# A change to a kernel

A Trainium2 kernel in raw Bass. Each change is traced through the code before it is run; then its result is given, and at the end why.

## The inputs

From the reference program:

~~~python
kernel_name = 'mk_conv_preact_d1_conv_nhwc384_839e98'
_drawn_inputs = setup_inputs
def setup_inputs(seed: int = 0):
    np.random.seed(seed)
    _w = jnp.asarray
    def _rec_inputs():
        import jax
        import jax.numpy as jnp
        _gk = jax.random.key(seed)
        x = -0.000357 + 1 * jax.random.normal(jax.random.fold_in(_gk, 1), (16, 56, 56, 384), jnp.float32)
        return x
    x = _rec_inputs()
    def _L0_conv_setup():
        import jax, jax.numpy as jnp
        import numpy as np
        WS = 7
        HEADS = 12
        HEAD_DIM = 32
        EMBED = 384
        SHIFTED = True
        DISP = WS // 2
        N = WS * WS
        NEG = float('-inf')
        def _shift_masks():
            ul = np.zeros((N, N), np.float32)
            ul[-DISP * WS:, :-DISP * WS] = NEG
            ul[:-DISP * WS, -DISP * WS:] = NEG
            lr = np.zeros((WS, WS, WS, WS), np.float32)
            lr[:, -DISP:, :, :-DISP] = NEG
            lr[:, :-DISP, :, -DISP:] = NEG
            lr = lr.reshape(N, N)
            return (ul, lr)
        def _rel_indices():
            idx = np.array([[x, y] for x in range(WS) for y in range(WS)])
            rel = idx[None, :, :] - idx[:, None, :] + WS - 1
            return rel
        key = jax.random.key(seed)
        k1, k2, k3, k4, k5 = jax.random.split(key, 5)
        B, H, W = (16, 56, 56)
        x = jax.random.normal(k1, (B, H, W, EMBED), jnp.float32)
        w_qkv = jax.random.normal(k2, (3 * HEADS * HEAD_DIM, EMBED), jnp.float32) * 0.02
        pos_emb = jax.random.normal(k3, (2 * WS - 1, 2 * WS - 1), jnp.float32)
        w_out = jax.random.normal(k4, (EMBED, HEADS * HEAD_DIM), jnp.float32) * 0.02
        b_out = jax.random.normal(k5, (EMBED,), jnp.float32) * 0.02
        return {'x': x, 'w_qkv': w_qkv, 'pos_emb': pos_emb, 'w_out': w_out, 'b_out': b_out}
    _L0_conv_all = _L0_conv_setup()
    _L0_conv_in = {k: v for k, v in _L0_conv_all.items() if k in ('w_qkv', 'pos_emb', 'w_out', 'b_out', )}
    del _L0_conv_all
    return {
        "x": x,
        "L0_conv_w_qkv": _L0_conv_in["w_qkv"],
        "L0_conv_pos_emb": _L0_conv_in["pos_emb"],
        "L0_conv_w_out": _L0_conv_in["w_out"],
        "L0_conv_b_out": _L0_conv_in["b_out"],
    }
def setup_inputs(seed=0):
    import zlib
    import numpy as np
    out = dict(_drawn_inputs(seed))
    spreads = {}
    factors = {'L0_conv_b_out': 2.851}
    for name, (base, spread) in spreads.items():
        noise = np.random.default_rng([zlib.crc32(name.encode()), seed]).standard_normal(out[name].shape)
        drawn = base * np.exp(spread * noise) if base else spread * noise
        out[name] = jnp.asarray(drawn.astype(out[name].dtype))
    for name, factor in factors.items():
        out[name] = (out[name] * factor).astype(out[name].dtype)
    return out
~~~

## The kernel

This version passes the check below. Parts that the changes do not touch are left out, as marked.

~~~python
# ... lines 1 to 4 stand in the diff
B, H, W, C = 16, 56, 56, 384
WS, HEADS, HD = 7, 12, 32
DISP = WS // 2
N = WS * WS
NW = W // WS
ROWS = B * (H // WS)
PAIRS = NW // 2
PT = 2 * N
# ... lines 13 to 15 left out
KC = C // 128
GROUPS = 32
GC = C // GROUPS
EPS = 1e-5
TALL = WS - DISP
BIG = 1e30
SP_, SLABS, ST = 112, 4, 7
HALVES = 2 * SLABS
IMG_ROWS = H // WS
LAST = ROWS // 2 - 1
# ... lines 26 to 33 left out
BIAS_ROWS, MASK_ROWS, MAX_ROWS = (0, 64), (49, 50, 51, 125, 126), (52, 113)
# ... lines 35 to 38 left out
def constants():
# ... lines 40 to 43 left out
    for kind in range(2):
# ... lines 45 to 53 left out
    low, right = tok // WS >= TALL, tok % WS >= TALL
# ... lines 55 to 58 left out
    for at in BIAS_ROWS:
# ... lines 60 to 63 left out
    for at in MAX_ROWS:
# ... lines 65 to 70 left out
        for edge in range(2):
# ... lines 72 to 88 left out
    return np.concatenate([t[n] for n, _ in CONSTS], axis=1)
def need(eng, sem, value):
    if isinstance(value, int) and value <= 0:
        return
    eng.wait_ge(sem, value)
FILL = [([("q", 0)], [("k", 0)], [("q", 1)]),
# ... lines 95 to 97 left out
ROW_UNITS = [u for parts in FILL for part in parts for u in part]
STAT_KINDS = ("mean", "var")
FZ_MEAN, FZ_SPREAD, FZ = 6, 8, 21
# ... lines 101 to 125 stand in the diff
    RMAX = bass.bass_isa.ReduceOp.max
    xt = x.rearrange("b h (e s) c -> b (h e) s c", s=SLABS * ST)
    ctx = ExitStack()
    with ctx:
# ... lines 130 to 164 left out
        bc = sb("bc", [128, 4, N], fp32)
        sx = sb("sx", [SP_, 2, ST, C], fp32)
# ... lines 167 to 216 left out
        s_slab = [sem("slab_loaded_first"), sem("slab_loaded_second")]
        s_bn = sem("slab_measured")
        s_fz = sem("statistics_step")
# ... lines 220 to 223 left out
        s_pj = sem("unit_in_psum")
        s_pjr = sem("unit_taken")
# ... lines 226 to 247 left out
        s_out = sem("output_in_psum")
        s_fin = sem("output_made")
        K_LOW, K_HIGH, Q_HIGH, Q_LOW = range(4)
# ... lines 251 to 267 stand in the diff
            dram = dram_[image]
            split = 2 * WS * na
            pieces = []
            if pair < PAIRS - 1:
                c0 = 2 * WS * pair + DISP
                pieces.append((0, split, dram[bass.ds(row_a, na), c0:c0 + 2 * WS, :]))
                pieces.append((split, PT, dram[bass.ds(row_b, nb), c0:c0 + 2 * WS, :]))
            else:
                c0, k = 2 * WS * pair + DISP, 2 * WS - DISP
                pieces.append((0, k * na, dram[bass.ds(row_a, na), c0:W, :].rearrange("r c f -> c r f")))
                pieces.append((k * na, split, dram[bass.ds(row_a, na), 0:DISP, :].rearrange("r c f -> c r f")))
                pieces.append((split, split + k * nb, dram[bass.ds(row_b, nb), c0:W, :].rearrange("r c f -> c r f")))
                pieces.append((split + k * nb, PT, dram[bass.ds(row_b, nb), 0:DISP, :].rearrange("r c f -> c r f")))
            for a, b, d in pieces:
                t = tile_of[a:b]
                if load:
# ... lines 284 to 298 stand in the diff
            sp.dma_start(cst[:, :], const[:, :]).then_inc(s_const, 16)
            sp.dma_start(wnat[:, :, :], w_qkv.rearrange("(a p) c -> p a c", p=128)).then_inc(s_const, 16)
            sp.dma_start(wonat[:, :, :], w_out.rearrange("(a p) c -> p a c", p=128)).then_inc(s_const, 16)
            sp.dma_start(brow[:, :], b_out.rearrange("(a c) -> a c", a=1)).then_inc(s_const, 16)
            def slab(img, s, b):
                sp.dma_start(sx[:, b, :, :], xt[img, :, s * ST:(s + 1) * ST, :]).then_inc(s_slab[b], 16)
            slab(0, 0, 0)
            slab(0, 1, 1)
            sp.wait_ge(s_init, 1)
            row = 2 * WS - 1
            for r in range(WS):
                windows = bass.AP(pos.tensor, r * row, [[1, WS], [row, WS], [1, WS]])
# ... lines 311 to 322 stand in the diff
            sp.wait_ge(s_bn, SLABS - 1)
            slab(1, 0, 0)
            sp.wait_ge(s_bn, SLABS + 1)
            slab(1, 1, 0)
            def reach(sem, value):
                if not (isinstance(value, int) and value <= 0):
                    sp.wait_ge(sem, value)
                    sp.sem_inc(s_reached, 1)
            def stack_row(b, done_units, free):
                reach(s_pjr, done_units)
                reach(s_st, free)
                for part, (kp, qp) in enumerate(((K_HIGH, Q_HIGH), (K_HIGH, Q_LOW), (K_LOW, Q_HIGH))):
                    to = slice(32 * part, 32 * part + 32)
                    for g in range(4):
# ... lines 337 to 372 stand in the diff
        def _(pool):
            nc.gpsimd.memset(bn[:, :], 0.0).then_inc(s_init, 1)
# ... lines 375 to 384 left out
            def x_low(unit, index, slot, b, c, used):
                pool.wait_ge(s_pjr, unit)
                pool.wait_ge(s_xh, index + 1)
# ... lines 388 to 394 stand in the diff
                need(pool, s_store[j], STORES[j % 4] * n)
                nc.gpsimd.tensor_tensor(xb[:, j, :], xs[:, j // 4, j % 4, :], bout[:, :], ALU.add).then_inc(s_xb, 1)
            for c in range(KC):
                x_low(ROW_FIRST - KC + c + 1, c, c % 2, 0, c, 0)
            for c in range(KC):
                x_low(ROW_FIRST + ROW_UNITS.index(("x", c)) + 1, KC + c, (KC + c) % 2, 1, c, 0)
            pool.wait_ge(s_pjr, 14)
            for j in range(3):
                residual(j, 0, j)
            def split_probabilities(t, x_lows):
                pool.wait_ge(s_rb, t + 1)
                pool.wait_ge(s_xb, min(t + 5, 8 * (LAST + 1)) if isinstance(t, int) else t + 5)
                pool.wait_ge(s_xl, x_lows)
                pool.wait_ge(s_ph, t + 1)
# ... lines 409 to 437 stand in the diff
            def high(unit, kind, i, b, p_free, stack_sem, stack_need, bank):
                act.wait_ge(s_pj, unit)
                if kind == "v":
# ... lines 441 to 447 left out
            def x_high(unit, slot, b, c, used):
                act.wait_ge(s_pjr, unit)
                need(act, s_pj, used)
                nc.scalar.activation(xh[:, b, c, :, 0:N], xn[:, slot, :, :], ACT.Copy).then_inc(s_xh, 1)
            act.wait_ge(s_init, 8)
            for c in range(KC):
                x_high(ROW_FIRST - KC + c + 1, c % 2, 0, c, 0)
            u = ROW_FIRST
            for kind, i in ROW_UNITS:
                if kind == "x":
                    x_high(u + 1, (KC + i) % 2, 1, i, 0)
# ... lines 459 to 490 stand in the diff
                nc.scalar.activation(ath[:, :, :], at_out[:, :, 0:PT], ACT.Copy).then_inc(s_ah, 1)
            def shift_rows(t):
# ... lines 493 to 495 left out
            def probabilities(t):
# ... lines 497 to 502 left out
                for w in range(2):
                    rows = slice(w * PAD, (w + 1) * PAD)
                    e = nc.scalar.activation(
                        ph[rows, :, w * PAD:w * PAD + N].rearrange("p (a h) n -> p a h n", a=2),
# ... lines 507 to 516 stand in the diff
            attended_high(end - 2)
            attended_high(end - 1)
        @block.vector
        def _(dve):
# ... lines 521 to 525 left out
            def measure(slab_slot, groups, done, b=0):
                for g in groups:
                    last = nc.vector.bn_stats(st6[:, slab_slot, g, :], sx[:, b, :, g * GC:(g + 1) * GC])
                if done:
                    last.then_inc(s_bn, 1)
            nc.vector.memset(ps_sa[:, :, :], 0.0).then_inc(s_zero, 1)
            dve.wait_ge(s_slab[0], 16)
            measure(0, range(GROUPS), True)
            dve.wait_ge(s_const, 16 * (4 + 2 * WS))
# ... lines 535 to 554 left out
            for w in range(2):
                cols = slice(w * PAD, w * PAD + N)
                for part, at in ((bhi, 0), (blo, 64)):
                    nc.vector.tensor_copy(bt[at:at + N, :, cols],
                                          part[at:at + N, :].unsqueeze(1).broadcast_to([N, 4, N])).then_inc(s_bias, 1)
# ... lines 560 to 566 left out
            for kind in ("w", "o"):
                for c in range(KC):
                    for a in range(3 if kind == "w" else 1):
# ... lines 570 to 572 left out
                        dve.wait_ge(s_pj, u + 1)
                        nc.vector.tensor_scalar(hi_[:, c, cols], ps_pj[u % 2][:, 0:C], s, None, ALU.mult).then_inc(s_cast, 1)
                        dve.wait_ge(s_cast, u + 1)
                        nc.vector.scalar_tensor_tensor(lo_[:, c, cols], ps_pj[u % 2][:, 0:C], s, hi_[:, c, cols],
                                                       ALU.mult, ALU.subtract).then_inc(s_pjr, 1)
                        u += 1
            dve.wait_ge(s_pj, u + 1)
            nc.vector.tensor_tensor(bc[:, :, :], mask_c, ps_pj[u % 2][:, 0:N].unsqueeze(1).broadcast_to([128, 4, N]),
                                    ALU.add).then_inc(s_pjr, 1)
            u += 1
            dve.wait_ge(s_pj, u + 1)
            nc.vector.tensor_copy(bout[:, :], ps_pj[u % 2][0:PT, 0:C]).then_inc(s_pjr, 1)
            u += 1
            def stat_sums():
                nc.vector.tensor_reduce(red1[:, :], st6[:, :, :, 1:5:3].rearrange("p s g e -> p g s e"), AX.XY,
                                        ALU.add).then_inc(s_fz, 1)
                nc.vector.tensor_reduce(red2[:, :], st6[:, :, :, 2:6:3].rearrange("p s g e -> p g s e"), AX.XY,
                                        ALU.add).then_inc(s_fz, 1)
            def stat_mean(unit, bank):
                dve.wait_ge(s_pj, unit)
                nc.vector.tensor_copy(meanb[:, :], ps_pj[bank][:, 0:GROUPS]).then_inc(s_pjr, 1)
            def stat_after_mean(slot, base, i):
                dve.wait_ge(s_fz, base + 2 + i)
# ... lines 596 to 612 left out
                ins.then_inc(s_fz, 1)
            def stat_var(unit, bank):
                dve.wait_ge(s_pj, unit)
                nc.vector.tensor_scalar(varb[:, :], ps_pj[bank][:, 0:GROUPS], EPS, None, ALU.add).then_inc(s_pjr, 1)
                dve.wait_ge(s_pjr, unit)
                nc.vector.tensor_scalar(rs1[:, :].bitcast(i32), varb[:, :].bitcast(i32), 1, None,
                                        ALU.logical_shift_right).then_inc(s_fz, 1)
            def stat_root(slot, base, i):
                v, y = varb[:, :], rs0[:, :]
                dve.wait_ge(s_fz, base + FZ_SPREAD + 1 + i)
# ... lines 623 to 636 left out
                ins.then_inc(s_fz, 1)
            for s in range(1, SLABS):
                dve.wait_ge(s_slab[s % 2], 16 * (s // 2 + 1))
# ... lines 640 to 643 left out
            dve.wait_ge(s_pjr, u + 1)
# ... lines 645 to 650 left out
            dve.wait_ge(s_slab[0], 16 * 3)
            measure(0, range(GROUPS), True)
            dve.wait_ge(s_fz, FZ)
            def x_norm(unit, bank, index, slot, img, c):
                dve.wait_ge(s_pj, unit)
                need(dve, s_xh, index - 1)
                need(dve, s_xl, index - 1)
                nc.vector.tensor_scalar(xn[:, slot, :, :].rearrange("p w n -> p (w n)"), ps_pj[bank][:, 0:RT],
                                        coef[:, img, c:c + 1], coef[:, img, KC + c:KC + c + 1],
                                        ALU.subtract, ALU.mult).then_inc(s_pjr, 1)
            def low(bank, hi, kind, i, b, p_free, stack_sem, stack_need):
                dve.wait_ge(s_hi, hi)
                if kind == "v":
                    need(dve, s_pv, p_free)
                    nc.vector.tensor_tensor(vl[:, b, i, :, :], ps_pj[bank][:, 0:C].rearrange("p (h d) -> p h d", h=HEADS),
                                            vh[:, b, i, :, 0:HD], ALU.subtract).then_inc(s_pjr, 1)
                else:
                    need(dve, stack_sem, stack_need)
                    hp, lp = (K_HIGH, K_LOW) if kind == "k" else (Q_HIGH, Q_LOW)
                    nc.vector.tensor_tensor(qk[:, lp, i, :], ps_pj[bank][:, 0:RT], qk[:, hp, i, :],
                                            ALU.subtract).then_inc(s_pjr, 1)
            for c in range(KC):
                x_norm(u + 1, u % 2, c, c % 2, 0, c)
                u += 1
            h = 0
            for kind, i in ROW_UNITS:
                if kind == "x":
                    x_norm(u + 1, u % 2, KC + i, (KC + i) % 2, 0, i)
                else:
                    low(u % 2, h + 1, kind, i, 0, 0, None, 0)
# ... lines 681 to 704 stand in the diff
            def attended_low(t):
                dve.wait_ge(s_ah, t + 1)
# ... lines 707 to 717 left out
            def max_columns(part):
                at = MAX_ROWS[part]
# ... lines 720 to 740 left out
            def split_probabilities(t):
                dve.wait_ge(s_ph, t + 1)
# ... lines 743 to 768 stand in the diff
                    between(5)
# ... lines 770 to 800 stand in the diff
            normalize(end - 2)
            output(end - 3, 5)
            split_probabilities(end - 1)
            attended_low(end - 2)
            invert(end - 1)
            normalize(end - 1)
            output(end - 2, 6)
            attended_low(end - 1)
            output(end - 1, 7)
        @block.tensor
        def _(pe):
            mm = nc.tensor.matmul
            def bank_free(unit):
                need(pe, s_pjr, unit - 2)
            pe.wait_ge(s_const, 16 * (4 + 2 * WS))
            u = 0
            for kind in ("w", "o"):
                for c in range(KC):
                    for a in range(3 if kind == "w" else 1):
# ... lines 820 to 823 left out
                        m.then_inc(s_pj, 1)
# ... lines 825 to 827 left out
            mm(ps_pj[u % 2][:, 0:N], const_of("flip", N), bs[0:N, :], start=True, stop=True).then_inc(s_pj, 1)
            u += 1
            bank_free(u + 1)
            mm(ps_pj[u % 2][0:PT, 0:C], const_of("ones", 1)[:, 0:PT], brow[:, :], start=True, stop=True).then_inc(s_pj, 1)
            u += 1
            def stat_unit(kind, unit, bank, fz):
                bank_free(unit)
                pe.wait_ge(s_fz, fz)
                mm(ps_pj[bank][:, 0:GROUPS], const_of("mean_of", SP_), (red1 if kind == "mean" else red4)[:, :],
                   start=True, stop=True).then_inc(s_pj, 1)
# ... lines 838 to 840 left out
            def x_unit(unit, bank, b, c, loaded):
                bank_free(unit)
                pe.wait_ge(s_load[b], loaded)
                for p in range(PAIRS):
                    m = nc.tensor.transpose(ps_pj[bank][:, p * PT:(p + 1) * PT], xs[:, b, p, c * 128:(c + 1) * 128],
                                            perm_in[:, 1 if p == PAIRS - 1 else 0, :])
                m.then_inc(s_pj, 1)
            def project_unit(unit, bank, kind, i, b, x_ready):
# ... lines 849 to 861 left out
                m.then_inc(s_pj, 1)
            for c in range(KC):
                x_unit(u + 1, u % 2, 0, c, LOADS)
                u += 1
            for kind, i in ROW_UNITS:
                if kind == "x":
                    x_unit(u + 1, u % 2, 1, i, LOADS)
# ... lines 869 to 882 stand in the diff
                for hi in range(HH):
                    c, g = divmod(hh * HH + hi, 4)
                    for w in range(2):
                        cols = slice((2 * p + w) * N, (2 * p + w + 1) * N)
                        k_, q_ = stack[0:96, b, g, 0, c, cols], stack[0:96, b, g, 1, c, cols]
# ... lines 888 to 895 stand in the diff
                need(pe, s_tc, t)
                for hh in range(2):
                    m = score_blocks(ps_sa, odd, p, hh, False, start=True, stop=True)
                m.then_inc(s_sa, 1)
            def shift_rows(t):
                pe.wait_ge(s_ml, t + 1)
                need(pe, s_tc, t)
# ... lines 903 to 924 stand in the diff
                    mm(out, ph[:, h, :], v, start=True, stop=False, skip_group_check=True)
                    mm(out[:, 0:HD], ph[:, h, :], vl[:, odd, p, h, :], start=False, stop=False, skip_group_check=True)
                    m = mm(out, pl[:, h, :], v, start=False, stop=True, skip_group_check=True)
                m.then_inc(s_pv, 1)
            def transpose_attended(t, k):
                pe.wait_ge(s_av, t + 1)
                need(pe, s_fin, t)
                for c in range(KC):
                    m = nc.tensor.transpose(at_out[:, c, :],
                                            av[:, 4 * c:4 * c + 4, :].rearrange("p h d -> p (h d)"),
                                            perm_out[:, 1 if k % 4 == PAIRS - 1 else 0, :])
                m.then_inc(s_at, 1)
            def project_out(t):
                pe.wait_ge(s_al, t + 1)
                for c in range(KC):
                    for n_, (a, w) in enumerate(((ath, woh), (ath, wol), (atl, woh))):
# ... lines 941 to 981 stand in the diff
def kernel(x, L0_conv_w_qkv, L0_conv_pos_emb, L0_conv_w_out, L0_conv_b_out):
    import concourse.bacc as bacc
    from concourse.bass_utils import run_bass_kernel_spmd
# ... lines 985 to 989 left out
    out = nc.dram_tensor("out", (B, H, W, C), mybir.dt.float32, kind="ExternalOutput").ap()
# ... lines 991 to 993 left out
~~~

## The check

Each version is built for the chip and then run in the instruction-level simulator with its race detector on. The run must end, and the outputs must be finite and agree with the reference within bounds. A version can fail by a data race, a semaphore race, a deadlock, NaN or inf, wrong values, a read of memory that it has not written, or a refusal by the build. The simulator fills memory that was never written with NaN and refuses most reads of bytes that still belong to an earlier tile. The race detector takes semaphore waits and drains, with what follows from them, as order. Queue order serves between TensorE's matmuls and transposes, except in the row-tile case below; on another engine it does not order a compute instruction's write after an earlier compute instruction's read, whatever the distance. It also counts as data races, when nothing orders them, two engines on one PSUM bank and 32-partition quadrant, reads included; two matmuls from different row tiles of one tiling mode into one bank and quadrant; and two Pool instructions in which different Q7 cores both read or both write the same 16 partitions, the cores being counted from each operand's start partition. A wait on an engine's compute instruction covers its earlier compute instructions. Most reads of SBUF or PSUM bytes last written under another tensor's name are refused, padding included.

## Change 1, to the kernel above

~~~diff
--- before.py
+++ after.py
@@ -1,4 +1,5 @@
 from contextlib import ExitStack
+from dataclasses import dataclass
 import numpy as np
 import concourse.bass as bass
 from concourse import mybir
@@ -101,25 +102,57 @@
 MEAN_STEPS, ROOT_STEPS = FZ_SPREAD - 2, FZ - FZ_SPREAD - 1
 BS_MADE, SC_MADE = 13, 17
 BN_AT = [13, 9, 5, 5, 0, 0, 0, 0]
-def step_units(k):
+PARTS = IMG_ROWS // 2
+STAT_PART = PARTS - 2
+@dataclass(frozen=True)
+class Tick:
+    image: object
+    part: int
+    @property
+    def n(self):
+        return self.image * PARTS + self.part
+    @property
+    def known(self):
+        return isinstance(self.image, int)
+    @property
+    def first(self):
+        return self.known and self.n == 0
+    @property
+    def last(self):
+        return self.known and self.n == LAST
+    @property
+    def measures(self):
+        return not (self.known and self.image == B - 1)
+    @property
+    def finishes(self):
+        return self.part == STAT_PART and self.measures
+    @property
+    def back(self):
+        return Tick(self.image, self.part - 1) if self.part else Tick(self.image - 1, PARTS - 1)
+    @property
+    def ahead_image(self):
+        return self.image + (self.part + 1) // PARTS
+def step_units(tk, k):
     first, second, third = FILL[k % 4]
-    return first, second, [("mean", 0)] * (k == 4) + [("var", 0)] * (k == 5) + third
-def all_units(ks):
-    return [u for k in ks for part in step_units(k) for u in part]
-UNITS = len(all_units(range(8)))
+    return first, second, [("mean", 0)] * (k == 4 and tk.finishes) + [("var", 0)] * (k == 5 and tk.finishes) + third
+def units_in(tk, ks=range(8)):
+    return [u for k in ks for part in step_units(tk, k) for u in part]
 PRO_UNITS = 12 + 2 + 2 + 3 + 13
-def unit_at(k, kind, i):
-    return len(all_units(range(k))) + all_units([k]).index((kind, i))
-def x_before(k):
-    return [(k - 1, u, c) for u, c in all_units([k - 1]) if u == "x"] if k else []
-assert not any(u == "x" for u, _ in all_units([7]))
-X_TICK = [next(k for k in range(4) if ("x", c) in all_units([k])) for c in range(KC)]
+IMAGE_UNITS = sum(len(units_in(Tick(0, part))) for part in range(PARTS))
+def units_before(tk):
+    return PRO_UNITS + tk.image * IMAGE_UNITS + sum(len(units_in(Tick(tk.image, part))) for part in range(tk.part))
+def unit_at(tk, k, kind, i):
+    return len(units_in(tk, range(k))) + units_in(tk, [k]).index((kind, i))
+def x_before(tk, k):
+    return [(k - 1, u, c) for u, c in units_in(tk, [k - 1]) if u == "x"] if k else []
+assert not any(u == "x" for u, _ in units_in(Tick(0, 0), [7]))
+X_TICK = [next(k for k in range(4) if ("x", c) in units_in(Tick(0, 0), [k])) for c in range(KC)]
 ROW_FIRST = PRO_UNITS - 13
-def v_unit(n, odd, p):
-    if isinstance(n, int) and n == 0 and odd == 0:
+def v_unit(tk, odd, p):
+    if tk.first and odd == 0:
         return ROW_FIRST + ROW_UNITS.index(("v", p))
-    k = (0 if odd else 4) + (2 if p < 2 else 3)
-    return PRO_UNITS + UNITS * (n if odd else n - 1) + unit_at(k, "v", p)
+    k, by = (0 if odd else 4) + (2 if p < 2 else 3), tk if odd else tk.back
+    return units_before(by) + unit_at(by, k, "v", p)
 def build(nc, x, w_qkv, pos, w_out, b_out, const, y):
     fp32, f16, bf16, i32 = mybir.dt.float32, mybir.dt.float16, mybir.dt.bfloat16, mybir.dt.int32
     ALU, ACT, AX = mybir.AluOpType, mybir.ActivationFunctionType, mybir.AxisListType
@@ -251,17 +284,17 @@
         STACK = 12 * 16
         LOADS = (2 * 3 + 4) * 16
         STORES = [32, 32, 32, 64]
-        def unit_count(n, k, kind, i):
-            return PRO_UNITS + UNITS * n + unit_at(k, kind, i) + 1
-        def hi_index(n, k, kind, i):
-            before = 10 + 20 * n + 10 * (k // 4)
+        def unit_count(tk, k, kind, i):
+            return units_before(tk) + unit_at(tk, k, kind, i) + 1
+        def hi_index(tk, k, kind, i):
+            before = 10 + 20 * tk.n + 10 * (k // 4)
             return before + [u for u in ROW_UNITS if u[0] != "x"].index((kind, i))
-        def x_units(n, k, c):
-            return 6 + 6 * n + 3 * (k // 4) + c
-        def x_free(n, odd):
-            if isinstance(n, int) and n == 0 and not odd:
+        def x_units(tk, k, c):
+            return 6 + 6 * tk.n + 3 * (k // 4) + c
+        def x_free(tk, odd):
+            if tk.first and not odd:
                 return ROW_FIRST + ROW_UNITS.index(("v", PAIRS - 1)) + 1
-            return unit_count(n if odd else n - 1, 3 if odd else 7, "v", PAIRS - 1)
+            return unit_count(tk if odd else tk.back, 3 if odd else 7, "v", PAIRS - 1)
         def move_row(eng, dram_, tile_of, sems, pair, load, at):
             na, nb = TALL, DISP
             image, row_a, row_b = at
@@ -284,15 +317,15 @@
                     eng.dma_start(t, d).then_inc(sems, 16)
                 else:
                     eng.dma_start(d, t).then_inc(sems, 16)
-        def rows_of(n, odd):
-            first = 2 * WS * (n & 3) + WS * odd
-            after = 2 * WS * ((n + 1) & 3) if odd else first + WS
-            return (n >> 2) & (B - 1), first + DISP, after
-        def bias_kind(n, odd, pair):
+        def rows_of(tk, odd):
+            first = 2 * WS * tk.part + WS * odd
+            after = 2 * WS * ((tk.part + 1) % PARTS) if odd else first + WS
+            return tk.image, first + DISP, after
+        def ahead(tk):
+            return Tick(tk.ahead_image, (tk.part + 1) % PARTS)
+        def bias_kind(tk, odd, pair):
             edge = 1 if pair == PAIRS - 1 else 0
-            if not odd:
-                return edge
-            return (((n & 3) + 1) >> 2) * 2 + edge
+            return (2 if odd and tk.part == PARTS - 1 else 0) + edge
         block = ctx.enter_context(nc.Block())
         @block.sync
         def _(sp):
@@ -311,12 +344,12 @@
                 for at in (0, 64):
                     q = at + r * WS
                     sp.dma_start(bn[q:q + WS, :].rearrange("p (r c) -> p r c", r=WS), windows).then_inc(s_const, 16)
-            def load_row(n, odd):
-                at = rows_of(n, odd)
+            def load_row(tk, odd):
+                at = rows_of(tk, odd)
                 for p in range(PAIRS):
                     move_row(sp, x, xs[:, odd, p, :], s_load[odd], p, True, at)
-            load_row(0, 0)
-            load_row(0, 1)
+            load_row(Tick(0, 0), 0)
+            load_row(Tick(0, 0), 1)
             for s in range(2, SLABS):
                 sp.wait_ge(s_bn, s - 1)
                 slab(0, s, s % 2)
@@ -337,36 +370,39 @@
                         sp.dma_start(stack[to, b, g, :, :, :],
                                      qk[32 * g:32 * g + 32, kp:qp + 1:qp - kp, :, :]).then_inc(s_stack[b], 16)
             stack_row(0, ROW_FIRST + ROW_UNITS.index(("k", KC - 1)) + 1, 0)
-            def step(n, first=False, last=False):
+            def step(tk):
+                n = tk.n
                 for k in range(8):
                     odd, p, t = k // 4, k % 4, 8 * n + k
-                    if p == 0 and not last:
+                    if p == 0 and not tk.last:
                         reach(s_xb, 8 * n + 4 * odd + 4)
-                        reach(s_pj, ROW_FIRST + 13 if first and odd else
-                             (ROW_FIRST if first else unit_count(n - 1, 4 * odd + X_TICK[2], "x", 2)))
-                        load_row(n + 1, odd)
-                    if p == 2 and not (last and odd):
-                        stack_row(1 - odd, unit_count(n, 4 * odd + 1, "k", 2), 8 * n + 4 * odd)
-                    if k == 5 and not last:
-                        m = n + 2
+                        reach(s_pj, ROW_FIRST + 13 if tk.first and odd else
+                             (ROW_FIRST if tk.first else unit_count(tk.back, 4 * odd + X_TICK[2], "x", 2)))
+                        load_row(ahead(tk), odd)
+                    if p == 2 and not (tk.last and odd):
+                        stack_row(1 - odd, unit_count(tk, 4 * odd + 1, "k", 2), 8 * n + 4 * odd)
+                    if k == 5 and tk.measures:
                         reach(s_bn, SLABS + 2 + n)
-                        slab_at = (m & 3) * ST
-                        img = ((m >> 2) + 1) & (B - 1)
-                        sp.dma_start(sx[:, 0, :, :], xt[img, :, bass.ds(slab_at, ST), :]).then_inc(s_slab[0], 16)
-                    if not (first and k < 3):
-                        store(t - 3, n, k - 3)
-            def store(t, n, j):
+                        slab_at = ((tk.part + 2) % PARTS) * ST
+                        img = (tk.image + (tk.part + 2) // PARTS + 1) & (B - 1)
+                        sp.dma_start(sx[:, 0, :, :], xt[img, :, slab_at:slab_at + ST, :]).then_inc(s_slab[0], 16)
+                    if not (tk.first and k < 3):
+                        store(t - 3, tk, k - 3)
+            def store(t, tk, j):
                 reach(s_fin, t + 1)
                 if j < 0:
-                    n, j = n - 1, j + 8
-                at = rows_of(n, j // 4)
+                    tk, j = tk.back, j + 8
+                at = rows_of(tk, j // 4)
                 move_row(sp, y, xb[:, j, :], s_store[j], j % 4, False, at)
-            step(0, first=True)
-            with nc.sync.Fori(1, LAST) as n:
-                step(n)
-            step(LAST, last=True)
+            def image(m):
+                for part in range(PARTS):
+                    step(Tick(m, part))
+            image(0)
+            with nc.sync.Fori(1, B - 1) as m:
+                image(m)
+            image(B - 1)
             for j in range(5, 8):
-                store(8 * LAST + j, LAST, j)
+                store(8 * LAST + j, Tick(B - 1, PARTS - 1), j)
             for j in range(8):
                 sp.wait_ge(s_store[j], STORES[j % 4] * (LAST + 1))
         @block.gpsimd
@@ -388,7 +424,7 @@
                 need(pool, s_pj, used)
                 nc.gpsimd.tensor_tensor(xl[:, b, c, :, 0:N], xn[:, slot, :, :], xh[:, b, c, :, 0:N],
                                         ALU.subtract).then_inc(s_xl, 1)
-            def residual(t, n, j, first=False):
+            def residual(t, n, j):
                 if j >= 8:
                     n, j = n + 1, j - 8
                 pool.wait_ge(s_load[j // 4], LOADS * (n + 1))
@@ -409,29 +445,33 @@
                 need(pool, s_pv, t)
                 nc.gpsimd.tensor_tensor(pl[PAD:, :, PAD:PAD + N], pf[PAD:, :, :], ph[PAD:, :, PAD:PAD + N],
                                         ALU.subtract).then_inc(s_pl[1], 1)
-            def x_lows(n, k):
-                for at, kind, c in x_before(k):
+            def x_lows(tk, k):
+                for at, kind, c in x_before(tk, k):
                     odd = at // 4
-                    x_low(unit_count(n, at, kind, c), x_units(n, at, c), (odd + c) % 2, odd, c, x_free(n, odd))
-            def step(n, first=False, last=False):
+                    x_low(unit_count(tk, at, kind, c), x_units(tk, at, c), (odd + c) % 2, odd, c, x_free(tk, odd))
+            def step(tk):
+                n = tk.n
                 for k in range(8):
                     t = 8 * n + k
-                    if not (last and k >= 4):
-                        x_lows(n, k)
-                    if not (last and k + 3 >= 8):
-                        residual(t + 3, n, k + 3, first)
-                    if not (first and k < 1):
-                        split_probabilities(t - 1, n * 6 + 6 + sum(len(x_before(i)) for i in range(min(k + 1, 4) if last else k + 1)))
+                    if not (tk.last and k >= 4):
+                        x_lows(tk, k)
+                    if not (tk.last and k + 3 >= 8):
+                        residual(t + 3, n, k + 3)
+                    if not (tk.first and k < 1):
+                        split_probabilities(t - 1, n * 6 + 6 + sum(len(x_before(tk, i)) for i in range(min(k + 1, 4) if tk.last else k + 1)))
                         pool.wait_ge(s_pl[1], t)
                     pool.wait_ge(s_tc, t + 1)
                     nc.gpsimd.tensor_tensor(
                         rb[:, :, :, :], tq[:, :, :].unsqueeze(2).broadcast_to([128, 2, HH, N]),
                         const_of("own_head").unsqueeze(1).unsqueeze(3).broadcast_to([128, 2, HH, N]),
                         ALU.mult).then_inc(s_rb, 1)
-            step(0, first=True)
-            with nc.gpsimd.Fori(1, LAST) as n:
-                step(n)
-            step(LAST, last=True)
+            def image(m):
+                for part in range(PARTS):
+                    step(Tick(m, part))
+            image(0)
+            with nc.gpsimd.Fori(1, B - 1) as m:
+                image(m)
+            image(B - 1)
             split_probabilities(8 * (LAST + 1) - 1, 6 * LAST + 9)
         @block.scalar
         def _(act):
@@ -459,32 +499,32 @@
                 else:
                     high(u + 1, kind, i, 0, 0, None, 0, u % 2)
                 u += 1
-            def units(n, k, part):
-                base = PRO_UNITS + UNITS * n
+            def units(tk, k, part):
+                base, n = units_before(tk), tk.n
                 odd = k // 4
-                for kind, i in step_units(k)[part]:
-                    j = unit_at(k, kind, i)
+                for kind, i in step_units(tk, k)[part]:
+                    j = unit_at(tk, k, kind, i)
                     if kind not in STAT_KINDS and kind != "x":
                         high(base + j + 1, kind, i, 1 - odd, 8 * n + 4 * odd - 4 + i + 1,
                              s_stack[odd], STACK * (n + 1), j % 2)
-            def x_highs(n, k):
-                for at, kind, c in x_before(k):
+            def x_highs(tk, k):
+                for at, kind, c in x_before(tk, k):
                     odd = at // 4
-                    x_high(unit_count(n, at, kind, c), (odd + c) % 2, odd, c, x_free(n, odd))
-            def step(n, first=False, last=False):
+                    x_high(unit_count(tk, at, kind, c), (odd + c) % 2, odd, c, x_free(tk, odd))
+            def step(tk):
                 for k in range(8):
-                    t = 8 * n + k
-                    if not (first and k < 3):
+                    t = 8 * tk.n + k
+                    if not (tk.first and k < 3):
                         attended_high(t - 3)
-                    if not (last and k >= 4):
-                        units(n, k, 0)
-                        x_highs(n, k)
-                        units(n, k, 1)
-                    if not (first and k < 1):
+                    if not (tk.last and k >= 4):
+                        units(tk, k, 0)
+                        x_highs(tk, k)
+                        units(tk, k, 1)
+                    if not (tk.first and k < 1):
                         probabilities(t - 1)
                     shift_rows(t)
-                    if not (last and k >= 4):
-                        units(n, k, 2)
+                    if not (tk.last and k >= 4):
+                        units(tk, k, 2)
             def attended_high(t):
                 act.wait_ge(s_at, t + 1)
                 need(act, s_out, t)
@@ -507,10 +547,13 @@
                         ps_st[rows, :, 0:HH * N].rearrange("p a (h n) -> p a h n", h=HH), ACT.Exp, scale=sc[rows, 0:1])
                 e.then_inc(s_ph, 1)
             act.wait_ge(s_pre, SC_MADE)
-            step(0, first=True)
-            with nc.scalar.Fori(1, LAST) as n:
-                step(n)
-            step(LAST, last=True)
+            def image(m):
+                for part in range(PARTS):
+                    step(Tick(m, part))
+            image(0)
+            with nc.scalar.Fori(1, B - 1) as m:
+                image(m)
+            image(B - 1)
             end = 8 * (LAST + 1)
             attended_high(end - 3)
             probabilities(end - 1)
@@ -681,24 +724,24 @@
                     h += 1
                 u += 1
             assert u == PRO_UNITS
-            def units(n, k, part, first):
-                base, odd = PRO_UNITS + UNITS * n, k // 4
-                for kind, i in step_units(k)[part]:
-                    j = unit_at(k, kind, i)
+            def units(tk, k, part):
+                base, odd, n = units_before(tk), k // 4, tk.n
+                for kind, i in step_units(tk, k)[part]:
+                    j = unit_at(tk, k, kind, i)
                     if kind == "x":
                         if i == 0:
-                            dve.wait_ge(s_fz, FZ * (n + 1))
-                        x_norm(base + j + 1, j % 2, x_units(n, k, i), (odd + i) % 2, (n + 1) >> 2, i)
+                            dve.wait_ge(s_fz, FZ * (tk.ahead_image + 1))
+                        x_norm(base + j + 1, j % 2, x_units(tk, k, i), (odd + i) % 2, tk.ahead_image, i)
                     elif kind == "mean":
                         stat_mean(base + j + 1, j % 2)
                     elif kind == "var":
                         stat_var(base + j + 1, j % 2)
                     else:
-                        low(j % 2, hi_index(n, k, kind, i) + 1, kind, i, 1 - odd,
+                        low(j % 2, hi_index(tk, k, kind, i) + 1, kind, i, 1 - odd,
                             8 * n + 4 * odd - 4 + i + 1, s_stack[odd], STACK * (n + 1))
-            def logits(t, n, k):
+            def logits(t, tk, k):
                 dve.wait_ge(s_sa, t + 1)
-                bias = bc[:, bias_kind(n, k // 4, k % 4), :]
+                bias = bc[:, bias_kind(tk, k // 4, k % 4), :]
                 nc.vector.tensor_tensor(lg[:, :, :, :], ps_sa[:, :, 0:HH * N].rearrange("p a (h n) -> p a h n", h=HH),
                                         bias.unsqueeze(1).unsqueeze(1).broadcast_to([128, 2, HH, N]),
                                         ALU.add).then_inc(s_lg, 1)
@@ -743,26 +786,26 @@
                 need(dve, s_pv, t)
                 nc.vector.tensor_tensor(pl[0:PAD, :, 0:N], pf[0:PAD, :, :], ph[0:PAD, :, 0:N],
                                         ALU.subtract).then_inc(s_pl[0], 1)
-            def step(n, first=False, last=False):
-                measured = 0
+            def step(tk):
+                measured, n = 0, tk.n
                 steps = iter([(stat_after_mean, i) for i in range(MEAN_STEPS)] + [(stat_root, i) for i in range(ROOT_STEPS)])
                 def between(since=4):
-                    if last or k < since:
+                    if not tk.finishes or k < since:
                         return
                     f, i = next(steps, (None, 0))
                     if f:
                         if f is stat_after_mean and i == 0:
-                            dve.wait_ge(s_pjr, unit_count(n, 4, "mean", 0))
-                        f(((n + 1) >> 2) + 1, FZ * (n + 1), i)
+                            dve.wait_ge(s_pjr, unit_count(tk, 4, "mean", 0))
+                        f(tk.image + 1, FZ * (tk.image + 1), i)
                 for k in range(8):
                     t = 8 * n + k
-                    logits(t, n, k)
+                    logits(t, tk, k)
                     maxima(t, k)
-                    if not (last and k >= 4):
-                        units(n, k, 0, first)
-                    if not (first and k < 3):
+                    if not (tk.last and k >= 4):
+                        units(tk, k, 0)
+                    if not (tk.first and k < 3):
                         attended_low(t - 3)
-                    if not last and k == 4:
+                    if tk.finishes and k == 4:
                         dve.wait_ge(s_bn, SLABS + 2 + n)
                         stat_sums()
                     maxima_by_window(t, k)
@@ -770,31 +813,34 @@
                     maxima_high(t)
                     between(5)
                     maxima_low(t)
-                    if not (first and k < 2):
+                    if not (tk.first and k < 2):
                         invert(t - 2)
-                    if not (first and k < 2):
+                    if not (tk.first and k < 2):
                         normalize(t - 2)
-                    if not (last and k >= 4):
-                        units(n, k, 1, first)
-                    if not last and k == 0:
+                    if not (tk.last and k >= 4):
+                        units(tk, k, 1)
+                    if tk.measures and k == 0:
                         dve.wait_ge(s_slab[0], 16 * (4 + n))
-                    if not last and BN_AT[k]:
-                        measure((n + 1) & 3, range(measured, measured + BN_AT[k]), measured + BN_AT[k] == GROUPS)
+                    if tk.measures and BN_AT[k]:
+                        measure((tk.part + 1) % PARTS, range(measured, measured + BN_AT[k]), measured + BN_AT[k] == GROUPS)
                         measured += BN_AT[k]
                     between(5)
-                    if not (first and k < 3):
+                    if not (tk.first and k < 3):
                         output(t - 3, k - 3)
                     between(5)
-                    if not (first and k < 1):
+                    if not (tk.first and k < 1):
                         split_probabilities(t - 1)
-                    if not (last and k >= 4):
-                        units(n, k, 2, first)
+                    if not (tk.last and k >= 4):
+                        units(tk, k, 2)
                     between()
                     between()
-            step(0, first=True)
-            with nc.vector.Fori(1, LAST) as n:
-                step(n)
-            step(LAST, last=True)
+            def image(m):
+                for part in range(PARTS):
+                    step(Tick(m, part))
+            image(0)
+            with nc.vector.Fori(1, B - 1) as m:
+                image(m)
+            image(B - 1)
             end = 8 * (LAST + 1)
             attended_low(end - 3)
             invert(end - 2)
@@ -869,14 +915,14 @@
                 else:
                     project_unit(u + 1, u % 2, kind, i, 0, KC)
                 u += 1
-            def units(n, k, part, last):
-                base, odd = PRO_UNITS + UNITS * n, k // 4
-                for kind, i in step_units(k)[part]:
-                    j = unit_at(k, kind, i)
+            def units(tk, k, part):
+                base, odd, n = units_before(tk), k // 4, tk.n
+                for kind, i in step_units(tk, k)[part]:
+                    j = unit_at(tk, k, kind, i)
                     if kind == "x":
-                        x_unit(base + j + 1, j % 2, odd, i, LOADS * (n + (1 if last else 2)))
+                        x_unit(base + j + 1, j % 2, odd, i, LOADS * (n + (1 if tk.last else 2)))
                     elif kind in STAT_KINDS:
-                        stat_unit(kind, base + j + 1, j % 2, FZ * (n + 1) + (2 if kind == "mean" else FZ_MEAN))
+                        stat_unit(kind, base + j + 1, j % 2, FZ * (tk.image + 1) + (2 if kind == "mean" else FZ_MEAN))
                     else:
                         project_unit(base + j + 1, j % 2, kind, i, 1 - odd, 6 * n + 6 + 3 * odd)
             def score_blocks(out, b, p, hh, transposed, **flags):
@@ -888,8 +934,8 @@
                         a, r = (k_, q_) if transposed else (q_, k_)
                         m = mm(out[w * PAD:w * PAD + N, hh, hi * N:(hi + 1) * N], a, r, **flags)
                 return m
-            def scores(t, n, k):
-                odd, p = k // 4, k % 4
+            def scores(t, tk, k):
+                odd, p, n = k // 4, k % 4, tk.n
                 if p == 0:
                     pe.wait_ge(s_stack[odd], STACK * (n + 1))
                 need(pe, s_lg, t)
@@ -903,22 +949,22 @@
                 for hh in range(2):
                     m = mm(rows_out[:, hh, :], mt[:, hh, :], eb[:, :], start=True, stop=True)
                 m.then_inc(s_tp, 1)
-            def transposed_scores(t, n, k):
+            def transposed_scores(t, tk, k):
                 odd, p = k // 4, k % 4
                 pe.wait_ge(s_rb, t + 1)
                 need(pe, s_ph, t)
-                kind = bias_kind(n, odd, p)
+                kind = bias_kind(tk, odd, p)
                 for hh in range(2):
                     out = ps_st[:, hh, 0:HH * N]
                     mm(out, bt[:, kind, :], rb[:, hh, :, :].rearrange("p h n -> p (h n)"),
                        start=True, stop=False, skip_group_check=True)
                     m = score_blocks(ps_st, odd, p, hh, True, start=False, stop=True, skip_group_check=True)
                 m.then_inc(s_st, 1)
-            def attend(t, n, k):
+            def attend(t, tk, k):
                 odd, p = k // 4, k % 4
                 for w in range(2):
                     pe.wait_ge(s_pl[w], t + 1)
-                pe.wait_ge(s_pjr, v_unit(n, odd, p) + 1)
+                pe.wait_ge(s_pjr, v_unit(tk, odd, p) + 1)
                 need(pe, s_av, t)
                 for h in range(HEADS):
                     out, v = pv_out[:, h, :], vh[:, odd, p, h, :]
@@ -941,41 +987,44 @@
                         m = mm(ps_post[0:PT, 0:C], a[:, c, :], w[:, c, :], start=c == 0 and n_ == 0,
                                stop=c == KC - 1 and n_ == 2)
                 m.then_inc(s_out, 1)
-            def back(n, k, lag):
-                return (n, k - lag) if k >= lag else (n - 1, k - lag + 8)
-            def step(n, first=False, last=False):
+            def back(tk, k, lag):
+                return (tk, k - lag) if k >= lag else (tk.back, k - lag + 8)
+            def step(tk):
                 for k in range(8):
-                    t = 8 * n + k
-                    scores(t, n, k)
-                    if not (first and k < 3):
+                    t = 8 * tk.n + k
+                    scores(t, tk, k)
+                    if not (tk.first and k < 3):
                         transpose_attended(t - 3, k - 3 + 8)
-                    if not (last and k >= 4):
-                        units(n, k, 0, last)
-                    if not (first and k < 2):
-                        attend(t - 2, *back(n, k, 2))
-                    if not (last and k >= 4):
-                        units(n, k, 1, last)
-                    if not (first and k < 1):
-                        transposed_scores(t - 1, *back(n, k, 1))
-                    if not (first and k < 3):
+                    if not (tk.last and k >= 4):
+                        units(tk, k, 0)
+                    if not (tk.first and k < 2):
+                        attend(t - 2, *back(tk, k, 2))
+                    if not (tk.last and k >= 4):
+                        units(tk, k, 1)
+                    if not (tk.first and k < 1):
+                        transposed_scores(t - 1, *back(tk, k, 1))
+                    if not (tk.first and k < 3):
                         project_out(t - 3)
                     shift_rows(t)
-                    if not (last and k >= 4):
-                        units(n, k, 2, last)
+                    if not (tk.last and k >= 4):
+                        units(tk, k, 2)
+            def image(m):
+                for part in range(PARTS):
+                    step(Tick(m, part))
             pe.wait_ge(s_init, 8)
             pe.wait_ge(s_zero, 1)
             pe.wait_ge(s_bias, 7)
-            step(0, first=True)
-            with nc.tensor.Fori(1, LAST) as n:
-                step(n)
-            step(LAST, last=True)
+            image(0)
+            with nc.tensor.Fori(1, B - 1) as m:
+                image(m)
+            image(B - 1)
             end = 8 * (LAST + 1)
             transpose_attended(end - 3, 5)
-            attend(end - 2, LAST, 6)
-            transposed_scores(end - 1, LAST, 7)
+            attend(end - 2, Tick(B - 1, PARTS - 1), 6)
+            transposed_scores(end - 1, Tick(B - 1, PARTS - 1), 7)
             project_out(end - 3)
             transpose_attended(end - 2, 6)
-            attend(end - 1, LAST, 7)
+            attend(end - 1, Tick(B - 1, PARTS - 1), 7)
             project_out(end - 2)
             transpose_attended(end - 1, 7)
             project_out(end - 1)
~~~

### Trace

1. Hunks in the diff's order.
 - Import of `dataclass`.
 - `Tick`: derived `n`, `last`, `measures`, `finishes`, `back`, `ahead_image`. `mean`/`var` units appear only when `tk.finishes`. `units_before` replaces `UNITS * n`; this touches every `s_pj`/`s_pjr` target and the `ps_pj` bank parity.
 - `unit_count`, `hi_index`, `x_units`, `x_free` take a tick.
 - `rows_of`, `ahead`, `bias_kind`: DRAM rows, `bc`/`bt` index.
 - SP: `load_row`, slab prefetch into `sx`, stores, loop over images.
 - Pool: `x_lows`, loop.
 - ACT: `units`, `x_highs`, loop.
 - DVE: `units`, `between`, `stat_sums`, `measure`; `s_fz` targets change from `FZ * (n + 1)` to image counts; `coef` index.
 - PE: `stat_unit` target, `back`, `attend`, loop, tail.

2. Tick arithmetic. IMG_ROWS = 8, so PARTS = 4 and STAT_PART = 2. ROWS = 128, so LAST = 63. `n` = image*4 + part: Tick(0,0) is 0, Tick(7,2) is 30, Tick(15,3) is 63. `image(0)`, Fori 1 to 14 and `image(15)` cover 0 to 63 once. `back` of (m,0) is (m-1,3), the same `n` minus 1. Good.

3. Do units and banks still agree across engines? Per step there are 2*10 projections and 2*3 x units, 26; a finishing step adds `mean` and `var`, 28. Both are even and PRO_UNITS = 32 is even, so `j % 2` alternates without a break into the next base. IMAGE_UNITS = 26*3 + 28 = 106. Tick(1,0) begins at 138, Tick(14,0) at 1516, Tick(15,0) at 1622. Image 15 has no statistics, and `units_before` for its parts sums `units_in(Tick(15, part))`, each 26, which matches what is issued. For a register image, `known` is false and `measures` true, right for 1 to 14. PE, DVE, ACT and Pool all use `units_before`, so this closes.

4. Do the DRAM indices agree? Old `(((n & 3) + 1) >> 2) * 2` is 2 only at part 3 on the odd row; the new form gives the same. `ahead` of (0,3) is (1,0), and `load_row` is skipped at the last tick, so image 16 is never loaded. The slab index at n = 2 is `(2+2)%4` = 0 with image 0+1+1 = 2; old m = 4 gave slot 0 and image 2. At n = 59 the image is 16 & 15 = 0, in range.

5. Are the slabs of an image complete when its statistics are formed? Image 1 slot 0 is measured in the prologue, slots 1, 2, 3 in steps 0, 1, 2 (13+9+5+5 = 32 groups by k = 3). At Tick(0,2), k = 4, DVE waits `s_bn` >= 4+2+2 = 8: four prologue slabs, one for image 1, three from steps 0 to 2, total 8. Met. `coef` image 1 is then written. Image 15 is served by Tick(14,2). Complete.

6. How many `s_fz` increments does one statistics pass make? `stat_sums` 2, MEAN_STEPS = 8-2 = 6, `stat_var` 1, ROOT_STEPS = 21-8-1 = 12: 21 = FZ. The prologue ends with `dve.wait_ge(s_fz, FZ)`, 21. `between` at Tick(m,2) uses base `FZ * (m + 1)`: 21 for m = 0, 315 for m = 14. PE waits `FZ * (m+1) + 2` for the mean and +FZ_MEAN for its spread. The bases match what has been produced.

7. Are the x units' waits on `s_fz` reachable? The line is `dve.wait_ge(s_fz, FZ * (tk.ahead_image + 1))` for kind x, i = 0.
 - Tick(0,0): ahead_image = 0 + 1//4 = 0, target 21, met by the prologue.
 - Tick(0,3): ahead_image 1, target 42, met by Tick(0,2)'s pass.
 - Tick(7,3): ahead_image 8, target 189; prologue plus images 0 to 7 is 9*21 = 189, met.
 - Tick(14,3): ahead_image 15, target 336; prologue plus images 0 to 14 is 16*21 = 336, met.
 - Tick(15,0) to Tick(15,2): ahead_image 15, target 336, met.
 - Tick(15,3): ahead_image = 15 + 4//4 = 16, target 17*21 = 357.

8. Is that last wait really issued? At the last tick the guard is `if not (tk.last and k >= 4): units(tk, k, ...)`, so k = 0 to 3 runs its units. `X_TICK` finds each `("x", c)` in some k below 4, so `("x", 0)` is among them. The branch has no exception for `tk.last`; even PE has `LOADS * (n + (1 if tk.last else 2))` for this surplus x unit. The wait for 357 is issued.

9. Can anything bring `s_fz` from 336 to 357? Its increments come from `stat_sums`, the mean steps, `stat_var` and the root steps. After the prologue they run only under `tk.finishes`: the stat units through `step_units`, the others through `between` and the k == 4 test. `finishes` needs `measures`, which is false for image 15. No producer remains. In the old schedule steps 0 to 62 each made a pass, so 64 passes met the old target `FZ * 64` at n = 63; that balance is gone with the per-image schedule.

10. What follows from the stop? DVE halts at the first surplus x unit, before its `s_pjr` increment. PE's `bank_free` two units later needs that increment, ACT's `x_high` waits `s_pjr`, and the remaining `s_fin` targets never arrive, so SP's stores starve in `reach`. Every queue ends in a wait.

11. Remaining places. `coef[:, 16, ...]` is no longer written by any pass, so reading it would be a second matter, but the read stands behind the wait of step 7. The `st6` overwrite of slot 0 at part 3 follows DVE's waits on the increments of both reductions at part 2. `v_unit` for even rows uses `tk.back`, whose (m-1,3) unit count is the one issued. The extra slab DMA of image 14 needs only `s_bn` >= 4+2+59 = 65: five from the prologue and one from each of steps 0 to 59 give 65, reachable.

12. Weighing. Banks, units, rows and slabs balance through Tick(15,2). At Tick(15,3) one wait asks for 357 where 336 is the final value, on every schedule. No earlier race shows in the printed lines. The forecast is a hang in the last step.

Verdict before the run: it deadlocks (chance of passing: 3 in 100).

### Result

The version deadlocked.

~~~text
DeadlockException: Deadlock detected!
simulate(): machine quiescent with 5 timeline(s) still parked — deadlock:
  The program has branches, so an instruction said to be still to come may never run.
  Core 0: DVE is stuck at I-10493 (EventSemaphore, just before kernel.py:701): statistics_step (Sem110) is 336 and must be >= 357. Everything found on this core that adds to it has run; DVE I-9112 (TensorReduce, kernel.py:679) is the last in program order.
  Core 0: PE is stuck at I-24479 (EventSemaphore, just before kernel.py:891): unit_taken (Sem125) is 1705 and must be >= 1706. DVE I-10495 (TensorScalarPtr, kernel.py:701) would add 1, but comes 2 instructions after I-10493, where DVE is stuck; 7 more instructions would add to it.
  Core 0: ACT is stuck at I-5976 (EventSemaphore, just before kernel.py:531): attended_transposed (Sem146) is 503 and must be >= 504. PE I-24514 (Matmult, kernel.py:979) would add 1, but comes 33 instructions after I-24479, where PE is stuck; 8 more instructions would add to it.
  Core 0: SP is stuck at I-1777 (EventSemaphore, just before kernel.py:319): output_made (Sem150) is 502 and must be >= 503. DVE I-10498 (TensorScalarPtr, kernel.py:782) would add 1, but comes 4 instructions after I-10493, where DVE is stuck; 9 more instructions would add to it.
  Core 0: PL is stuck at I-3502 (EventSemaphore, just before kernel.py:425): unit_taken (Sem125) is 1705 and must be >= 1706. DVE I-10495 (TensorScalarPtr, kernel.py:701) would add 1, but comes 2 instructions after I-10493, where DVE is stuck; 7 more instructions would add to it.
~~~

## Trying a fix

Steps 7 to 9 found it: DVE's `statistics_step` stands at 336 and must reach 357, the target at Tick(15,3). Since `ahead_image` gives 16 there, `coef[:, 16]` from step 11 is also unwritten. Holding the property at 15 on the last tick mends both.

~~~diff
--- before.py
+++ after.py
@@ -132,5 +132,5 @@
     @property
     def ahead_image(self):
-        return self.image + (self.part + 1) // PARTS
+        return self.image if self.last else self.image + (self.part + 1) // PARTS
 def step_units(tk, k):
     first, second, third = FILL[k % 4]
~~~

At Tick(15,3) the wait becomes 16 * 21 = 336, already reached, and the surplus x units scale by written `coef` columns of image 15. Their results go to buffer 0, which no later projection reads, and `load_row` skips that tick. Register images keep the old arithmetic, because `last` is false for them. The remaining risk is a race or value fault that the stop hid in the last step or tail; the counts there otherwise match the old schedule. Chance of passing: 90 in 100.

The patched version passed the check.

The run confirms that the one-line patch ends the deadlock and that the checked outputs agree; it was not run on a chip. It cures the fault: both the wait and the `coef` column now name a pass that is made. It adds no order and gives up no part of the change. The try's words that the counts otherwise match the old schedule hold for their balance, not for their values: the last step's units began at 32 + 63 * 28 = 1796 before the change and begin at 1700 after it. The last tick's surplus x units remain, and leaving them out there would be another place to mend.

## Why change 1 failed

The deciding rule, from the code and the message, is that a wait above the final value of a semaphore that only rises never ends. A chip would hang as well. Before the change, steps 0 to 62 each made a statistics pass, so with the prologue 64 × 21 met `FZ * (n + 1)` at n = 63, and the surplus unit's wait was covered.

The trace in hindsight. The forecast was right. Steps 7 to 9 decided it. Recounted: Tick(15,3) begins at 1622 + 78 = 1700, and the message's missing unit 1706 is its sixth unit, the first surplus x unit. Step 6's wait for `FZ` closes the prologue's statistics pass, not the prologue: the first x units and the row units still follow it. Step 10 names `x_high` for ACT, which does wait on `s_pjr`; the message shows ACT stopping earlier, at the `s_at` wait of `attended_high`, 503 against 504. Step 11's (m-1,3) covers part 0 only; for other parts `tk.back` is the preceding part of the same image. Its second matter, a read of the unwritten `coef` entry 16, never ran; in the patched version the x units of the last tick read entry 15.

To carry over. When a change alters how often a producer of semaphore increments runs, compare every wait on that semaphore with the increments that can still arrive while it waits, the waits of the last step's surplus look-ahead work included.
